# Software pipeline of the edge-attention pass (`edges1`) rescheduled on the scalar, vector and tensor engines

A Trainium2 kernel in raw Bass, reviewed for correctness before it was run.

## The reference

~~~python
import numpy as np
import jax
import jax.numpy as jnp
def _softmax(x, axis=-1):
    return jax.nn.softmax(x, axis=axis)
def _gelu(x):
    return jax.nn.gelu(x, approximate=True)
def _silu(x):
    return jax.nn.silu(x)
def _sigmoid(x):
    return jax.nn.sigmoid(x)
def _layernorm(x, axis=-1, eps=1e-05):
    m = jnp.mean(x, axis=axis, keepdims=True)
    v = jnp.var(x, axis=axis, keepdims=True)
    return (x - m) / jnp.sqrt(v + eps)
def _scatter_add(tgt, idx, src, axis=0):
    return tgt.at[idx].add(src)
def _segment_sum(src, seg, n):
    return jax.ops.segment_sum(src, seg, n)
kernel_name = 'mk_gnn_preln_d2_gnn_r64_0e9eaa'
def setup_inputs(seed: int=0):
    np.random.seed(seed)
    _w = jnp.asarray
    def _rec_inputs():
        import jax
        import jax.numpy as jnp
        _gk = jax.random.key(seed)
        x = -0.000202 + 1 * jax.random.normal(jax.random.fold_in(_gk, 1), (100000, 128), jnp.float32)
        src = jax.random.randint(jax.random.fold_in(_gk, 2), (50000,), 0, 100000, jnp.int32)
        dst = jnp.minimum((100000 * jax.random.uniform(jax.random.fold_in(_gk, 3), (50000,)) ** 2.0).astype(jnp.int32), 99999)
        _o = jnp.argsort(dst, stable=True)
        src = src[_o]
        dst = dst[_o]
        edge_attr_4 = 0.000714719 + 1.00021 * jax.random.normal(jax.random.fold_in(_gk, 11), (50000, 4), jnp.float32)
        return (x, src, dst, edge_attr_4)
    x, src, dst, edge_attr_4 = _rec_inputs()
    def _L0_gnn_setup():
        import jax, jax.numpy as jnp
        import numpy as np
        N = 50000
        E = 12500
        IN_C = 128
        OUT_C = 128
        HEADS = 8
        BASES = 4
        N_AGG = 4
        HEAD_D = OUT_C // HEADS
        def _egc_forward(x, edge_index, bases_W, comb_W, comb_b, bias):
            n = x.shape[0]
            row, col = (edge_index[0], edge_index[1])
            bases = jnp.einsum('nc,bcd->nbd', x, bases_W).reshape(n, BASES * HEAD_D)
            msgs = bases[row]
            ones_e = jnp.ones((row.shape[0],), dtype=x.dtype)
            cnt = jax.ops.segment_sum(ones_e, col, num_segments=n)
            cnt_c = jnp.maximum(cnt, 1.0)[:, None]
            loops = jnp.arange(n, dtype=row.dtype)
            row_sl = jnp.concatenate([row, loops])
            col_sl = jnp.concatenate([col, loops])
            deg = jax.ops.segment_sum(jnp.ones((row_sl.shape[0],), dtype=x.dtype), col_sl, num_segments=n)
            dinv = jnp.where(deg > 0, jax.lax.rsqrt(deg), 0.0)
            norm = dinv[row_sl] * dinv[col_sl]
            symadd = jax.ops.segment_sum(norm[:, None] * bases[row_sl], col_sl, num_segments=n)
            s = jax.ops.segment_sum(msgs, col, num_segments=n)
            mean = s / cnt_c
            mx = jax.ops.segment_max(msgs, col, num_segments=n)
            mx = jnp.where(cnt[:, None] > 0, mx, 0.0)
            mean_sq = jax.ops.segment_sum(msgs * msgs, col, num_segments=n) / cnt_c
            var = mean_sq - mean * mean
            std = jnp.sqrt(jax.nn.relu(var) + 1e-05)
            aggs = jnp.stack([a.reshape(n, BASES, HEAD_D) for a in (symadd, mean, mx, std)], axis=2)
            w = x @ comb_W + comb_b
            w = jax.nn.softmax(w.reshape(n, HEADS, BASES * N_AGG), axis=-1)
            w = w.reshape(n, HEADS, BASES, N_AGG)
            z = jnp.einsum('nhba,nbad->nhd', w, aggs).reshape(n, OUT_C)
            return z + bias
        key = jax.random.key(seed)
        k1, k2, k3, k4, k5 = jax.random.split(key, 5)
        x = jax.random.normal(k1, (N, IN_C), dtype=jnp.float32)
        edge_index = jax.random.randint(k2, (2, E), 0, N, dtype=jnp.int64)
        glorot_scale = np.sqrt(6.0 / (IN_C + HEAD_D))
        bases_W = jax.random.uniform(k3, (BASES, IN_C, HEAD_D), dtype=jnp.float32, minval=-glorot_scale, maxval=glorot_scale)
        fan = IN_C
        lim = np.sqrt(1.0 / fan)
        comb_W = jax.random.uniform(k4, (IN_C, HEADS * BASES * N_AGG), dtype=jnp.float32, minval=-lim, maxval=lim)
        comb_b = jax.random.uniform(k5, (HEADS * BASES * N_AGG,), dtype=jnp.float32, minval=-lim, maxval=lim)
        bias = jnp.zeros((OUT_C,), dtype=jnp.float32)
        return {'x': x, 'edge_index': edge_index, 'bases_W': bases_W, 'comb_W': comb_W, 'comb_b': comb_b, 'bias': bias}
    _L0_gnn_all = _L0_gnn_setup()
    _L0_gnn_in = {k: v for k, v in _L0_gnn_all.items() if k in ('bases_W', 'comb_W', 'comb_b', 'bias')}
    del _L0_gnn_all
    def _L1_gnn_setup():
        import jax, jax.numpy as jnp
        import numpy as np
        N_NODES = 50000
        N_EDGES = 12500
        HIDDEN = 128
        HEADS = 4
        HEAD_DIM = HIDDEN // HEADS
        EDGE_DIM = 4
        LN_EPS = 1e-05
        def _layer_norm(x, g, b):
            mu = jnp.mean(x, axis=-1, keepdims=True)
            var = jnp.mean(jnp.square(x - mu), axis=-1, keepdims=True)
            return (x - mu) * jax.lax.rsqrt(var + LN_EPS) * g + b
        key = jax.random.key(seed)
        ks = jax.random.split(key, 20)
        s = 0.02
        def w(k, shape):
            return jax.random.normal(k, shape, dtype=jnp.float32) * s
        return {'x': jax.random.normal(ks[0], (N_NODES, HIDDEN), dtype=jnp.float32), 'edge_index': jax.random.randint(ks[1], (2, N_EDGES), 0, N_NODES, dtype=jnp.int32), 'edge_attr': jax.random.normal(ks[2], (N_EDGES, EDGE_DIM), dtype=jnp.float32), 'ln1_g': jnp.ones((HIDDEN,), jnp.float32), 'ln1_b': jnp.zeros((HIDDEN,), jnp.float32), 'Wq': w(ks[3], (HIDDEN, HIDDEN)), 'bq': jnp.zeros((HIDDEN,), jnp.float32), 'Wk': w(ks[4], (HIDDEN, HIDDEN)), 'bk': jnp.zeros((HIDDEN,), jnp.float32), 'Wv': w(ks[5], (HIDDEN, HIDDEN)), 'bv': jnp.zeros((HIDDEN,), jnp.float32), 'We': w(ks[6], (EDGE_DIM, HIDDEN)), 'Wskip': w(ks[7], (HIDDEN, HIDDEN)), 'bskip': jnp.zeros((HIDDEN,), jnp.float32), 'Wbeta': w(ks[8], (3 * HIDDEN, 1)), 'ln2_g': jnp.ones((HIDDEN,), jnp.float32), 'ln2_b': jnp.zeros((HIDDEN,), jnp.float32), 'W1': w(ks[9], (HIDDEN, 4 * HIDDEN)), 'b1': jnp.zeros((4 * HIDDEN,), jnp.float32), 'W2': w(ks[10], (4 * HIDDEN, HIDDEN)), 'b2': jnp.zeros((HIDDEN,), jnp.float32)}
    _L1_gnn_all = _L1_gnn_setup()
    _L1_gnn_in = {k: v for k, v in _L1_gnn_all.items() if k in ('ln1_g', 'ln1_b', 'Wq', 'bq', 'Wk', 'bk', 'Wv', 'bv', 'We', 'Wskip', 'bskip', 'Wbeta', 'ln2_g', 'ln2_b', 'W1', 'b1', 'W2', 'b2')}
    del _L1_gnn_all
    return {'x': x, 'src': src, 'dst': dst, 'edge_attr_4': edge_attr_4, 'L0_gnn_bases_W': _L0_gnn_in['bases_W'], 'L0_gnn_comb_W': _L0_gnn_in['comb_W'], 'L0_gnn_comb_b': _L0_gnn_in['comb_b'], 'L0_gnn_bias': _L0_gnn_in['bias'], 'L1_gnn_ln1_g': _L1_gnn_in['ln1_g'], 'L1_gnn_ln1_b': _L1_gnn_in['ln1_b'], 'L1_gnn_Wq': _L1_gnn_in['Wq'], 'L1_gnn_bq': _L1_gnn_in['bq'], 'L1_gnn_Wk': _L1_gnn_in['Wk'], 'L1_gnn_bk': _L1_gnn_in['bk'], 'L1_gnn_Wv': _L1_gnn_in['Wv'], 'L1_gnn_bv': _L1_gnn_in['bv'], 'L1_gnn_We': _L1_gnn_in['We'], 'L1_gnn_Wskip': _L1_gnn_in['Wskip'], 'L1_gnn_bskip': _L1_gnn_in['bskip'], 'L1_gnn_Wbeta': _L1_gnn_in['Wbeta'], 'L1_gnn_ln2_g': _L1_gnn_in['ln2_g'], 'L1_gnn_ln2_b': _L1_gnn_in['ln2_b'], 'L1_gnn_W1': _L1_gnn_in['W1'], 'L1_gnn_b1': _L1_gnn_in['b1'], 'L1_gnn_W2': _L1_gnn_in['W2'], 'L1_gnn_b2': _L1_gnn_in['b2']}
def reference(x, src, dst, edge_attr_4, L0_gnn_bases_W, L0_gnn_comb_W, L0_gnn_comb_b, L0_gnn_bias, L1_gnn_ln1_g, L1_gnn_ln1_b, L1_gnn_Wq, L1_gnn_bq, L1_gnn_Wk, L1_gnn_bk, L1_gnn_Wv, L1_gnn_bv, L1_gnn_We, L1_gnn_Wskip, L1_gnn_bskip, L1_gnn_Wbeta, L1_gnn_ln2_g, L1_gnn_ln2_b, L1_gnn_W1, L1_gnn_b1, L1_gnn_W2, L1_gnn_b2):
    import jax
    import jax.numpy as jnp
    def _L0_gnn_ref(x, edge_index, bases_W, comb_W, comb_b, bias):
        import jax, jax.numpy as jnp
        import numpy as np
        N = 50000
        E = 12500
        IN_C = 128
        OUT_C = 128
        HEADS = 8
        BASES = 4
        N_AGG = 4
        HEAD_D = OUT_C // HEADS
        def _egc_forward(x, edge_index, bases_W, comb_W, comb_b, bias):
            n = x.shape[0]
            row, col = (edge_index[0], edge_index[1])
            bases = jnp.einsum('nc,bcd->nbd', x, bases_W).reshape(n, BASES * HEAD_D)
            msgs = bases[row]
            ones_e = jnp.ones((row.shape[0],), dtype=x.dtype)
            cnt = jax.ops.segment_sum(ones_e, col, num_segments=n)
            cnt_c = jnp.maximum(cnt, 1.0)[:, None]
            loops = jnp.arange(n, dtype=row.dtype)
            row_sl = jnp.concatenate([row, loops])
            col_sl = jnp.concatenate([col, loops])
            deg = jax.ops.segment_sum(jnp.ones((row_sl.shape[0],), dtype=x.dtype), col_sl, num_segments=n)
            dinv = jnp.where(deg > 0, jax.lax.rsqrt(deg), 0.0)
            norm = dinv[row_sl] * dinv[col_sl]
            symadd = jax.ops.segment_sum(norm[:, None] * bases[row_sl], col_sl, num_segments=n)
            s = jax.ops.segment_sum(msgs, col, num_segments=n)
            mean = s / cnt_c
            mx = jax.ops.segment_max(msgs, col, num_segments=n)
            mx = jnp.where(cnt[:, None] > 0, mx, 0.0)
            mean_sq = jax.ops.segment_sum(msgs * msgs, col, num_segments=n) / cnt_c
            var = mean_sq - mean * mean
            std = jnp.sqrt(jax.nn.relu(var) + 1e-05)
            aggs = jnp.stack([a.reshape(n, BASES, HEAD_D) for a in (symadd, mean, mx, std)], axis=2)
            w = x @ comb_W + comb_b
            w = jax.nn.softmax(w.reshape(n, HEADS, BASES * N_AGG), axis=-1)
            w = w.reshape(n, HEADS, BASES, N_AGG)
            z = jnp.einsum('nhba,nbad->nhd', w, aggs).reshape(n, OUT_C)
            return z + bias
        return _egc_forward(x, edge_index, bases_W, comb_W, comb_b, bias)
    def _L1_gnn_ref(x, edge_index, edge_attr, ln1_g, ln1_b, Wq, bq, Wk, bk, Wv, bv, We, Wskip, bskip, Wbeta, ln2_g, ln2_b, W1, b1, W2, b2):
        import jax, jax.numpy as jnp
        import numpy as np
        N_NODES = 50000
        N_EDGES = 12500
        HIDDEN = 128
        HEADS = 4
        HEAD_DIM = HIDDEN // HEADS
        EDGE_DIM = 4
        LN_EPS = 1e-05
        def _layer_norm(x, g, b):
            mu = jnp.mean(x, axis=-1, keepdims=True)
            var = jnp.mean(jnp.square(x - mu), axis=-1, keepdims=True)
            return (x - mu) * jax.lax.rsqrt(var + LN_EPS) * g + b
        N, Hd = x.shape
        heads, d = (HEADS, Hd // HEADS)
        src, dst = (edge_index[0], edge_index[1])
        xn = _layer_norm(x, ln1_g, ln1_b)
        q = (xn @ Wq + bq).reshape(N, heads, d)
        k = (xn @ Wk + bk).reshape(N, heads, d)
        v = (xn @ Wv + bv).reshape(N, heads, d)
        e = (edge_attr @ We).reshape(-1, heads, d)
        kj = k[src] + e
        vj = v[src] + e
        alpha = jnp.sum(q[dst] * kj, axis=-1) * (1.0 / np.sqrt(d))
        m = jax.ops.segment_max(alpha, dst, num_segments=N)
        p = jnp.exp(alpha - m[dst])
        denom = jax.ops.segment_sum(p, dst, num_segments=N)
        attn = p / (denom[dst] + 1e-16)
        out = jax.ops.segment_sum(attn[..., None] * vj, dst, num_segments=N)
        out = out.reshape(N, Hd)
        x_r = xn @ Wskip + bskip
        beta = jax.nn.sigmoid(jnp.concatenate([out, x_r, out - x_r], axis=-1) @ Wbeta)
        h = beta * x_r + (1.0 - beta) * out
        x = x + h
        x2 = _layer_norm(x, ln2_g, ln2_b)
        h2 = jax.nn.relu(x2 @ W1 + b1) @ W2 + b2
        return x + h2
    edge_index = jnp.stack([src, dst])
    h = jnp.maximum(_layernorm(x, axis=-1), 0.0)
    x = x + _L0_gnn_ref(h, edge_index, L0_gnn_bases_W, L0_gnn_comb_W, L0_gnn_comb_b, L0_gnn_bias)
    h = jnp.maximum(_layernorm(x, axis=-1), 0.0)
    x = x + _L1_gnn_ref(h, edge_index, edge_attr_4, L1_gnn_ln1_g, L1_gnn_ln1_b, L1_gnn_Wq, L1_gnn_bq, L1_gnn_Wk, L1_gnn_bk, L1_gnn_Wv, L1_gnn_bv, L1_gnn_We, L1_gnn_Wskip, L1_gnn_bskip, L1_gnn_Wbeta, L1_gnn_ln2_g, L1_gnn_ln2_b, L1_gnn_W1, L1_gnn_b1, L1_gnn_W2, L1_gnn_b2)
    return x
_drawn_inputs = setup_inputs
def setup_inputs(seed=0):
    import zlib
    import numpy as np
    out = dict(_drawn_inputs(seed))
    spreads = {'L0_gnn_bias': (0.0, 0.1),
     'L1_gnn_ln1_g': (1.0, 0.6),
     'L1_gnn_ln1_b': (0.0, 0.8),
     'L1_gnn_bq': (0.0, 0.8),
     'L1_gnn_bk': (0.0, 0.8),
     'L1_gnn_bv': (0.0, 0.442),
     'L1_gnn_bskip': (0.0, 0.282),
     'L1_gnn_ln2_g': (1.0, 0.6),
     'L1_gnn_ln2_b': (0.0, 0.8),
     'L1_gnn_b1': (0.0, 0.422),
     'L1_gnn_b2': (0.0, 0.1)}
    factors = {'edge_attr_4': 7.796,
     'L0_gnn_comb_b': 7.679,
     'L1_gnn_Wq': 8.0,
     'L1_gnn_Wk': 8.0,
     'L1_gnn_We': 7.888,
     'L1_gnn_Wbeta': 8.0}
    for name, (base, spread) in spreads.items():
        noise = np.random.default_rng([zlib.crc32(name.encode()), seed]).standard_normal(out[name].shape)
        drawn = base * np.exp(spread * noise) if base else spread * noise
        out[name] = jnp.asarray(drawn.astype(out[name].dtype))
    for name, factor in factors.items():
        out[name] = (out[name] * factor).astype(out[name].dtype)
    return out
~~~

## The kernel before

This version passed the check below.

Parts that the change does not touch are left out, as marked.

~~~python
from contextlib import ExitStack
import concourse.bass as bass
from concourse import mybir
ALU = mybir.AluOpType
ACT = mybir.ActivationFunctionType
F32 = mybir.dt.float32
F16 = mybir.dt.float16
BF16 = mybir.dt.bfloat16
I32 = mybir.dt.int32
AX_X = mybir.AxisListType.X
P = 128
TILES = 4
GROUP = P * TILES
C = 128
EPS = 1e-5
NOWHERE = 1 << 20
HUGE = 3.0e38
INV_E = 0.36787944117144233
HEADS0, BASES, AGGS = 8, 4, 4
D0 = C // HEADS0
BD = BASES * D0
MIX = BASES * AGGS
AGG_ORDER = (1, 0, 3, 2)
HEADS1 = 4
D1 = C // HEADS1
EDGE_C = 4
HID = 4 * C
def after(g, n):
    return not isinstance(g, int) or g >= n
def skewed(eng, count, *stages, peel=0, width=2):
    deepest = max(lag for _, lag in stages)
    head = width * -(-(deepest + width) // width)
# ... lines 33 to 55 left out
class Scope:
# ... lines 57 to 59 left out
    def sb(self, name, shape, dt=F32):
        return self.ctx.enter_context(self.nc.sbuf_tensor(f"{self.tag}_{name}", list(shape), dt))
    def ps(self, name, shape, dt=F32):
        return self.ctx.enter_context(self.nc.psum_tensor(f"{self.tag}_ps_{name}", list(shape), dt))
    def sem(self, name):
        self.sems.append(self.ctx.enter_context(self.nc.semaphore(f"{self.tag}_{name}")))
# ... lines 66 to 72 left out
def prepare(nc, shape, keep, dram, src, dst):
    N, E, GE, GN = shape
    HB = GN // 2
# ... lines 76 to 308 left out
def edges0(nc, shape, keep, dram, x, bases_W, comb_W, comb_b):
    N, E, GE, GN = shape
    K = 2 * TILES
    with ExitStack() as ctx:
# ... lines 313 to 424 left out
        def _(act):
            def deviation(g, slot, turn):
# ... lines 427 to 429 left out
                act.activation(aggs[0:BD, slot, 1, :], relu_var[:, :], ACT.Sqrt, bias=keep["eps"][0:BD, :]).then_inc(s_std, 1)
            def columns(g, slot, turn):
                if after(g, 2):
                    act.wait_ge(s_mix, g - 1)
                for i in range(2):
                    act.wait_ge(s_turn, 2 * g + i + 1)
                    act.activation(hT[:, slot, i, :], p_turn[:, :], ACT.Relu).then_inc(s_hT, 1)
            def roots(g, slot, turn):
                act.wait_ge(s_var, g + 1)
                act.activation(root[:, slot, :], var[:, slot, :], ACT.Sqrt, bias=keep["eps"][:, :]).then_inc(s_root, 1)
            def widen(g, slot, turn):
# ... lines 441 to 443 left out
                act.activation(wide[:, slot, :, BD:P], scale[:, slot, :].rearrange("p (j o) -> p j o", o=1).to_broadcast([P, TILES, P - BD]),
                               ACT.Copy).then_inc(s_wide, 1)
            def twins(g, slot, turn):
                act.wait_ge(s_bases, g + 1)
# ... lines 448 to 451 left out
                act.wait_ge(s_same[slot], 16 * (turn + 1))
                act.activation(barrier[BD:P, slot, :], same[BD:P, slot, :], ACT.Copy, scale=HUGE, bias=-HUGE).then_inc(s_barrier, 1)
            def mean_squares(g, slot, turn):
                act.wait_ge(s_mean, g + 1)
                if after(g, 1):
                    act.wait_ge(s_varb, g)
                act.activation(mean_sq[:, :], aggs[0:BD, slot, 0, :], ACT.Square).then_inc(s_meansq, 1)
            def normalise(g, slot, turn):
                act.wait_ge(s_shift, g + 1)
                if after(g, 2):
# ... lines 462 to 473 left out
        def _(v):
# ... lines 475 to 485 left out
            moment = Moments(v, s_moment, 3, 0)
            def row_stats(g, slot, turn):
                v.wait_ge(s_rows[slot], 128 * (turn + 1))
                if after(g, 1):
                    v.wait_ge(s_var, g)
                moment.stats(g, rows[:, slot], stats)
            def row_sums(g, slot, turn):
                moment.sums(g, stats, tmp)
            def row_means(g, slot, turn):
                if after(g, 2):
                    v.wait_ge(s_shift, g - 1)
# ... lines 497 to 500 left out
            def scales(g, slot, turn):
# ... lines 502 to 504 left out
                v.reciprocal(rstd[:, slot, :], root[:, slot, :]).then_inc(s_rstd, 1)
            def shifts(g, slot, turn):
                v.wait_ge(s_rstd, g + 1)
                v.tensor_tensor(shift[:, slot, :], lessmean[:, slot, :], rstd[:, slot, :], ALU.mult).then_inc(s_shift, 1)
# ... lines 509 to 552 left out
            def products(g, slot, turn):
# ... lines 554 to 564 left out
                v.reciprocal(inverse[:, slot, :], mixsum[:, :]).then_inc(s_inverse, 1)
            def finish(g, slot, turn):
                v.wait_ge(s_inverse, g + 1)
                v.wait_ge(s_reduced, TILES * (g + 1))
# ... lines 569 to 577 left out
        def _(pe):
            ident = keep["ident"]
            pe.wait_ge(s_ready, 1)
            pe.wait_ge(s_three, 48)
            def turns(g, slot, i):
                for k in range(TILES):
                    last = pe.transpose(p_turn[:, k * P:(k + 1) * P], normed[:, slot, i * TILES + k, :], ident[:, :])
# ... lines 585 to 590 left out
            def turn_destinations(g, slot, turn):
                pe.wait_ge(s_hT, 2 * g + 1)
                turns(g, slot, 1)
            def turn_back(g, slot, turn):
                pe.wait_ge(s_std, g + 1)
                pe.wait_ge(s_mean, g + 1)
# ... lines 597 to 601 left out
                last.then_inc(s_aggs, 1)
            def project(g, slot, turn):
                if after(g, 1):
                    pe.wait_ge(s_twin, g)
# ... lines 606 to 643 left out
def nodes0(nc, shape, keep, dram, x, bases_W, comb_W, comb_b, bias):
    N, E, GE, GN = shape
    JH = TILES * HEADS0
    with ExitStack() as ctx:
# ... lines 648 to 728 left out
        def _(pool):
# ... lines 730 to 755 left out
            def add_lone(g, slot, turn):
                pool.wait_ge(s_added, 2 * g + 2)
                pool.wait_ge(s_selfs, g + 1)
                pool.tensor_tensor(residual[:, slot, :, :].rearrange("p j (h d) -> p (j h) d", h=HEADS0),
                                   residual[:, slot, :, :].rearrange("p j (h d) -> p (j h) d", h=HEADS0), spread(lones[:, slot % 2, :], D0), ALU.add).then_inc(s_residual, 1)
            skewed(pool, GN, (scales, 0), (last_products, 3), (add, 2), (add_lone, 3), width=4)
        @block.scalar
        def _(act):
            def normalise(g, slot, turn):
                two = slot % 2
                act.wait_ge(s_shift, g + 1)
# ... lines 767 to 772 left out
            def exponent(g, slot, turn):
                act.wait_ge(s_sub, g + 1)
                act.activation(fold(mix[:, slot % 2, :, :]), fold(mix[:, slot % 2, :, :]), ACT.Exp).then_inc(s_exp, 1)
            def columns(g, slot, turn):
                if after(g, 2):
                    act.wait_ge(s_mix, g - 1)
                act.wait_ge(s_turn, g + 1)
                act.activation(hT[:, slot % 2, :], p_turn[:, :], ACT.Relu).then_inc(s_hT, 1)
            def copy_bases(g, slot, turn):
                act.wait_ge(s_mix, g + 1)
                if after(g, 4):
                    act.wait_ge(s_prod, g - 3)
                    act.wait_ge(s_prod_last, g - 3)
                act.activation(bases[:, slot, :, :], p_bases[:, :, :], ACT.Copy).then_inc(s_bases, 1)
            skewed(act, GN, (exponent, 2), (normalise, 0), (columns, 0), (copy_bases, 0), width=4)
        @block.vector
        def _(v):
# ... lines 790 to 864 left out
            def scale_sums(g, slot, turn):
# ... lines 866 to 870 left out
                v.tensor_tensor(part[:, :, :].rearrange("p j (h d) -> p (j h) d", h=HEADS0),
                                p_out[two][:, :, :].rearrange("p j (h d) -> p (j h) d", h=HEADS0), spread(selfs[:, two, :], D0), ALU.mult).then_inc(s_part, 1)
            def finish(g, slot, turn):
                two = slot % 2
                v.wait_ge(s_part, g + 1)
# ... lines 876 to 878 left out
                v.tensor_tensor(x1[:, two, :, :], part[:, :, :], residual[:, slot, :, :], ALU.add).then_inc(s_x1, 1)
            skewed(v, GN, (statistics, 0), (highest, 2), (sums, 0), (scale_sums, 5), (means, 0), (shift_down, 2), (variances, 0), (finish, 5),
                   (spread_out, 0), (weight_sums, 3), (products, 3), (more_products, 3), width=4)
        @block.tensor
        def _(pe):
            ident = keep["ident"]
            pe.wait_ge(s_ready, 1)
            pe.wait_ge(s_three, 48)
            def turns(g, slot, turn):
                pe.wait_ge(s_norm, g + 1)
                if after(g, 1):
# ... lines 890 to 892 left out
                last.then_inc(s_turn, 1)
            def project(g, slot, turn):
                two = slot % 2
                if after(g, 2):
# ... lines 897 to 905 left out
            def reduce(g, slot, turn):
# ... lines 907 to 913 left out
                last.then_inc(s_reduced, 1)
            skewed(pe, GN, (reduce, 4), (turns, 0), (project, 0), width=4)
def edges1(nc, shape, keep, dram, edge_attr, ln_g, ln_b, wts, biases, We):
    N, E, GE, GN = shape
    K = 2 * TILES
    names = ("k", "v", "q")
    with ExitStack() as ctx:
# ... lines 921 to 925 left out
        norm = m.sb("norm", [C, 2])
        w_edge = m.sb("w_edge", [TILES * EDGE_C, TILES, C])
        heads = m.sb("heads", [C, C])
        gidx = m.sb("gidx", [P, 2, K], I32)
        sidx = m.sb("sidx", [P, 2, TILES], I32)
        rows = m.sb("rows", [P, 2, K, C])
        attr = m.sb("attr", [P, 2, TILES, EDGE_C])
        same = m.sb("same", [P, 2, GROUP])
        barrier = m.sb("barrier", [P, 2, GROUP])
# ... lines 935 to 945 left out
        xT = m.sb("xT", [P, 2, 2, GROUP])
        attrT = m.sb("attrT", [TILES * EDGE_C, 2, P])
        qT = m.sb("qT", [P, 2, GROUP])
        vT = m.sb("vT", [P, 4, GROUP])
# ... lines 950 to 959 left out
        p_turn = m.ps("turn", [P, 2, GROUP])
        p_k, p_v, p_q = (m.ps(n, [P, GROUP]) for n in names)
        p_score = m.ps("score", [P, GROUP])
        p_numer = m.ps("numer", [P, TILES, C])
        p_denom = m.ps("denom", [P, TILES, C])
# ... lines 965 to 971 left out
        s_moment, s_var, s_root, s_factor, s_shift, s_norm = (m.sem(n) for n in ("moment", "var", "root", "factor", "shift", "norm"))
        s_turn, s_attrT, s_xT, s_k, s_qv, s_vq, s_qk, s_score = (m.sem(n) for n in ("turn", "attrT", "xT", "k", "qv", "vq", "qk", "score"))
        s_attrp, s_barrier, s_top, s_fade, s_prob, s_faded = (m.sem(n) for n in ("attrp", "barrier", "top", "fade", "prob", "faded"))
        s_pv, s_scan, s_back, s_inv, s_out = (m.sem(n) for n in ("pv", "scan", "back", "inv", "out"))
        s_den, s_tail = m.sem("den"), m.sem("tail")
# ... lines 977 to 982 left out
        def _(sp):
# ... lines 984 to 989 left out
            for j in range(TILES):
                sp.dma_start(w_edge[j * EDGE_C:(j + 1) * EDGE_C, j, :], We).then_inc(s_weights, 16)
            def load(g, slot, turn):
                if after(g, 2):
                    sp.wait_ge(s_attrp, g - 1)
                    sp.sem_inc(s_go, 1)
                if not isinstance(g, int) or g < full:
# ... lines 997 to 1005 left out
                sp.dma_start(same[:, slot, :], dram["same"][bass.ds(g, 1), :].to_broadcast([P, GROUP])).then_inc(s_same[slot], 16)
            skewed(sp, GE, (load, 0), peel=2)
        @block.gpsimd
        def _(pool):
# ... lines 1010 to 1016 left out
                pool.sem_inc(s_issue, 1)
                for k in range(K):
                    pool.indirect_dma_start(rows[:, slot, k, :], None, dram["x1"], bass.IndirectOffsetOnAxis(ap=gidx[:, slot, k:k + 1], axis=0)).then_inc(s_rows[slot], 16)
            def scatter(g, slot, turn):
                turn, slot = turn * 2 + slot // 2, slot % 2
                if after(g, 2):
                    pool.wait_ge(s_scatter[slot], 64 * turn)
                    pool.sem_inc(s_issue, 1)
                pool.tensor_copy(sidx[:, slot, :].rearrange("p (k o) -> p k o", o=1), index_of(keep, GE, (2, 3), g)).then_inc(s_sidx, 1)
                pool.wait_ge(s_sidx, g + 1)
                pool.wait_ge(s_out, g + 1)
                pool.sem_inc(s_issue, 1)
                for k in range(TILES):
                    pool.indirect_dma_start(dram["attended"], bass.IndirectOffsetOnAxis(ap=sidx[:, slot, k:k + 1], axis=0), outrow[:, slot, k, :], None,
                                            bounds_check=N - 1, oob_is_err=False).then_inc(s_scatter[slot], 16)
            skewed(pool, GE, (gather, 0), (scatter, 5), width=4)
            for i in range(2):
                pool.wait_ge(s_scatter[i], 64 * (GE // 2))
        @block.scalar
        def _(act):
            def roots(g, slot, turn):
                slot %= 2
                act.wait_ge(s_var, g + 1)
                if after(g, 2):
                    act.wait_ge(s_factor, g - 1)
                act.activation(root[:, slot, :], spreads[:, slot, :], ACT.Sqrt).then_inc(s_root, 1)
            def normalise(g, slot, turn):
                slot %= 2
                act.wait_ge(s_shift, g + 1)
                if after(g, 2):
                    act.wait_ge(s_turn, g - 1)
                for k in range(K):
                    last = act.activation(normed[:, slot, k, :], rectified[:, slot, k, :], ACT.Identity,
                                          scale=factor[:, slot, k:k + 1], bias=shift[:, slot, k:k + 1])
                last.then_inc(s_norm, 1)
            def barriers(g, slot, turn):
                turn, slot = turn * 2 + slot // 2, slot % 2
                act.wait_ge(s_same[slot], 16 * (turn + 1))
                if after(g, 2):
                    act.wait_ge(s_fade, 2 * (g - 1))
                act.activation(barrier[:, slot, :], same[:, slot, :], ACT.Copy, scale=HUGE, bias=-HUGE).then_inc(s_barrier, 1)
            def columns(g, slot, turn):
                slot %= 2
                if after(g, 2):
                    act.wait_ge(s_qv, g - 1)
                act.wait_ge(s_attrp, g + 1)
                act.activation(attrT[:, slot, :], p_k[0:TILES * EDGE_C, 0:P], ACT.Copy).then_inc(s_attrT, 1)
                act.wait_ge(s_turn, g + 1)
                act.activation(xT[:, slot, :, :], p_turn[:, :, :], ACT.Copy).then_inc(s_xT, 1)
            def query_value(g, slot, turn):
                if after(g, 2):
                    act.wait_ge(s_qk, g - 1)
                if after(g, 4):
                    act.wait_ge(s_pv, g - 3)
                act.wait_ge(s_qv, g + 1)
                act.activation(qT[:, slot % 2, :], p_q[:, :], ACT.Identity, bias=bias[:, 2:3])
                act.activation(vT[:, slot, :], p_v[:, :], ACT.Identity, bias=bias[:, 1:2]).then_inc(s_vq, 1)
            def exponents(g, slot, turn):
                slot %= 2
                act.wait_ge(s_fade, 2 * g + 2)
                act.activation(prob[:, slot, :], prob[:, slot, :], ACT.Exp).then_inc(s_prob, 1)
                act.activation(fade2[:, slot, :], fade2[:, slot, :], ACT.Exp).then_inc(s_faded, 1)
            act.wait_ge(s_bias, 1)
            skewed(act, GE, (columns, 2), (barriers, 2), (query_value, 2), (roots, 1), (normalise, 1), (exponents, 3), width=4)
        @block.vector
        def _(v):
            v.memset(w_edge[:, :, :], 0.0)
            v.memset(attr[:, :, :, :], 0.0).then_inc(s_zero, 1)
            v.memset(heads[:, :], 0.0).then_inc(s_const, 1)
            v.memset(top[:, 0, 0:1], 0.0)
            v.wait_ge(s_const, 1)
            for h in range(HEADS1):
                last = v.memset(heads[h * D1:(h + 1) * D1, h * D1:(h + 1) * D1], float(D1) ** -0.5)
            last.then_inc(s_const, 1)
            v.wait_ge(s_weights, 16 * n_load)
            last = v.tensor_scalar(fold(weight[:, :, :]), fold(raw[:, :, :]), norm[:, 0:1], None, ALU.mult)
            last.then_inc(s_ready, 1)
            v.wait_ge(s_ready, 2)
            v.tensor_tensor(bias[:, :], bias_raw[:, :], p_score[:, 0:3], ALU.add).then_inc(s_bias, 1)
            moment, rest_of = Moments(v, s_moment, 8, 0), Moments(v, s_moment, 8, 4)
            def row_stats(g, slot, turn):
                turn, slot = turn * 2 + slot // 2, slot % 2
                v.wait_ge(s_rows[slot], 128 * (turn + 1))
                if after(g, 1):
                    v.wait_ge(s_moment, 8 * g)
                moment.stats(g, rows[:, slot], stats)
            def row_sums(g, slot, turn):
                moment.sums(g, stats, tmp)
            def row_means(g, slot, turn):
                moment.mean(g, tmp, mean[:, :], 0.5)
            def rectify(g, slot, turn):
                slot %= 2
                if after(g, 2):
                    v.wait_ge(s_norm, g - 1)
                v.wait_ge(s_moment, 8 * g + 3)
                moment.variance(tmp, var[:, :])
                for k in range(K):
                    last = v.tensor_scalar(rectified[:, slot, k, :], rows[:, slot, k, :], mean[:, k:k + 1], 0.0, ALU.subtract, ALU.max)
                last.then_inc(s_moment, 1)
            def rectified_stats(g, slot, turn):
                v.wait_ge(s_moment, 8 * g + 4)
                v.tensor_scalar(floor[:, :], var[:, :], EPS, EPS, ALU.add, ALU.mult)
                rest_of.stats(g, rectified[:, slot % 2], stats2)
            def rectified_sums(g, slot, turn):
                rest_of.sums(g, stats2, tmp2)
            def rectified_means(g, slot, turn):
                if after(g, 2):
                    v.wait_ge(s_shift, g - 1)
                rest_of.mean(g, tmp2, lessmean2[:, slot % 2, :], -0.5)
            def rectified_variances(g, slot, turn):
                v.wait_ge(s_moment, 8 * g + 7)
                rest_of.variance(tmp2, var2[:, :]).then_inc(s_moment, 1)
            def both_spreads(g, slot, turn):
                v.wait_ge(s_moment, 8 * g + 8)
                v.tensor_tensor(spreads[:, slot % 2, :], floor[:, :], var2[:, :], ALU.add).then_inc(s_var, 1)
            def factors(g, slot, turn):
                slot %= 2
                v.wait_ge(s_root, g + 1)
                if after(g, 2):
                    v.wait_ge(s_norm, g - 1)
                v.reciprocal(factor[:, slot, :], root[:, slot, :]).then_inc(s_factor, 1)
            def shifts(g, slot, turn):
                slot %= 2
                v.wait_ge(s_factor, g + 1)
                v.tensor_tensor(shift[:, slot, :], lessmean2[:, slot, :], factor[:, slot, :], ALU.mult).then_inc(s_shift, 1)
            def score(g, slot, turn):
                slot %= 2
                v.wait_ge(s_k, g + 1)
                v.wait_ge(s_vq, g + 1)
                if after(g, 2):
                    v.wait_ge(s_score, g - 1)
                v.scalar_tensor_tensor(out=qk[:, slot, :], in0=p_k[:, :], scalar=bias[:, 0:1], in1=qT[:, slot, :],
                                       op0=ALU.add, op1=ALU.mult).then_inc(s_qk, 1)
            def running_top(g, slot, turn):
                slot %= 2
                first = isinstance(g, int) and g == 0
                v.wait_ge(s_score, g + 1)
                v.wait_ge(s_barrier, g + 1)
                if not first:
                    v.tensor_copy(top[:, slot, 0:1], top[:, 1 - slot, GROUP:GROUP + 1])
                v.tensor_tensor_scan(top[:, slot, 1:GROUP + 1], barrier[:, slot, :], p_score[:, :],
                                     0.0 if first else top[:, 1 - slot, GROUP:GROUP + 1], ALU.add, ALU.max).then_inc(s_top, 1)
            def fades(g, slot, turn):
                slot %= 2
                v.wait_ge(s_top, g + 1)
                v.tensor_tensor(fade[:, :], top[:, slot, 0:GROUP], barrier[:, slot, :], ALU.add).then_inc(s_fade, 1)
                v.tensor_tensor(prob[:, slot, :], p_score[:, :], top[:, slot, 1:GROUP + 1], ALU.subtract)
                v.wait_ge(s_fade, 2 * g + 1)
                v.tensor_tensor(fade2[:, slot, :], fade[:, :], top[:, slot, 1:GROUP + 1], ALU.subtract).then_inc(s_fade, 1)
            def accumulate(g, slot, turn):
                four, slot = slot, slot % 2
                def carry(tile):
                    return 0.0 if isinstance(g, int) and g == 0 else tile[:, 1 - slot, GROUP - 1:GROUP]
                v.wait_ge(s_prob, g + 1)
                v.tensor_tensor(pv[:, :], prob[:, slot, :], vT[:, four, :], ALU.mult).then_inc(s_pv, 1)
                v.wait_ge(s_faded, g + 1)
                v.tensor_tensor_scan(denom[:, slot, :], fade2[:, slot, :], prob[:, slot, :], carry(denom), ALU.mult, ALU.add)
                v.wait_ge(s_pv, g + 1)
                v.tensor_tensor_scan(numer[:, slot, :], fade2[:, slot, :], pv[:, :], carry(numer), ALU.mult, ALU.add).then_inc(s_scan, 1)
            def denominators(g, slot, turn):
                v.wait_ge(s_back, g + 1)
                if after(g, 1):
                    v.wait_ge(s_out, g)
                v.tensor_scalar(inverse[:, :].rearrange("p (j h) -> p j h", j=TILES), p_denom[:, :, 0:C:D1], 1e-16, None, ALU.add).then_inc(s_den, 1)
            def inverses(g, slot, turn):
                v.wait_ge(s_den, 2 * g + 1)
                v.reciprocal(inverse[:, :], inverse[:, :]).then_inc(s_den, 1)
            def finish(g, slot, turn):
                turn, slot = turn * 2 + slot // 2, slot % 2
                v.wait_ge(s_den, 2 * g + 2)
                if after(g, 2):
                    v.wait_ge(s_scatter[slot], 64 * turn)
                v.tensor_tensor(outrow[:, slot, :, :].rearrange("p j (h d) -> p (j h) d", h=HEADS1),
                                p_numer[:, :, :].rearrange("p j (h d) -> p (j h) d", h=HEADS1), spread(inverse[:, :], D1), ALU.mult).then_inc(s_out, 1)
            skewed(v, GE, (row_stats, 1), (denominators, 5), (row_sums, 1), (running_top, 3), (row_means, 1), (inverses, 5), (rectify, 1),
                   (rectified_stats, 1), (finish, 5), (rectified_sums, 1), (fades, 3), (rectified_means, 1), (accumulate, 4),
                   (rectified_variances, 1), (score, 2), (both_spreads, 1), (factors, 1), (shifts, 1), width=4)
        @block.tensor
        def _(pe):
            ident = keep["ident"]
            pe.wait_ge(s_weights, 16 * n_load)
            for i in range(3):
                last = pe.matmul(p_score[:, i:i + 1], raw[:, i, :], norm[:, 1:2], start=True, stop=True)
            last.then_inc(s_ready, 1)
            pe.wait_ge(s_ready, 2)
            pe.wait_ge(s_const, 2)
            pe.wait_ge(s_bias, 1)
            def scores(g, slot, turn):
                slot %= 2
                pe.wait_ge(s_qk, g + 1)
                if after(g, 1):
                    pe.wait_ge(s_fade, 2 * g)
                pe.matmul(p_score[:, :], heads[:, :], qk[:, slot, :], start=True, stop=True).then_inc(s_score, 1)
            def turn_back(g, slot, turn):
                slot %= 2
                pe.wait_ge(s_scan, g + 1)
                if after(g, 1):
                    pe.wait_ge(s_out, g)
                for j in range(TILES):
                    pe.transpose(p_numer[:, j, :], numer[:, slot, j * P:(j + 1) * P], ident[:, :])
                    last = pe.transpose(p_denom[:, j, :], denom[:, slot, j * P:(j + 1) * P], ident[:, :])
                last.then_inc(s_back, 1)
            def turns(g, slot, turn):
                turn, slot = turn * 2 + slot // 2, slot % 2
                if after(g, 1):
                    pe.wait_ge(s_qk, g)
                if isinstance(g, int) and g == full and tail_dmas:
                    pe.wait_ge(s_tail, 16 * tail_dmas)
                elif not isinstance(g, int) or g < full:
                    pe.wait_ge(s_attr[slot], 16 * (turn + 1))
                pe.transpose(p_k[0:TILES * EDGE_C, 0:P], fold(attr[:, slot, :, :]), ident[:, :]).then_inc(s_attrp, 1)
                pe.wait_ge(s_norm, g + 1)
                if after(g, 1):
                    pe.wait_ge(s_xT, g)
                for k in range(K):
                    last = pe.transpose(p_turn[:, k // TILES, (k % TILES) * P:(k % TILES + 1) * P], normed[:, slot, k, :], ident[:, :])
                last.then_inc(s_turn, 1)
            def project(g, slot, turn):
                slot %= 2
                pe.wait_ge(s_attrT, g + 1)
                pe.wait_ge(s_xT, g + 1)
                if after(g, 1):
                    pe.wait_ge(s_qk, g)
                    pe.wait_ge(s_vq, g)
                for i, bank in enumerate((p_k, p_v)):
                    pe.matmul(bank[:, :], weight[:, i, :], xT[:, slot, 0, :], start=True, stop=False)
                    for j in range(TILES):
                        last = pe.matmul(bank[:, j * P:(j + 1) * P], w_edge[:, j, :], attrT[:, slot, :], start=False, stop=(j == TILES - 1))
                last.then_inc(s_k, 1)
                pe.matmul(p_q[:, :], weight[:, 2, :], xT[:, slot, 1, :], start=True, stop=True).then_inc(s_qv, 1)
            skewed(pe, GE, (scores, 3), (turn_back, 5), (turns, 2), (project, 2), peel=2, width=4)
def nodes1(nc, shape, keep, dram, prm, out):
    N, E, GE, GN = shape
    CH = HID // P
    with ExitStack() as ctx:
        m = Scope(nc, ctx, "n1")
        skip_raw = m.sb("skip_raw", [C, C])
        w_skip = m.sb("w_skip", [C, C + 1])
        skip_row = m.sb("skip_row", [1, C])
        b_skip = m.sb("b_skip", [1, C + 1])
        norm = m.sb("norm", [C, 4])
        beta_rows = m.sb("beta_rows", [P, 3, C])
        beta_out = m.sb("beta_out", [P, C])
        beta_skip = m.sb("beta_skip", [P, C])
        scratch = m.sb("scratch", [P, 2, C])
        w1_raw = m.sb("w1_raw", [C, HID])
        w1 = m.sb("w1", [C, HID])
        b1_raw = m.sb("b1_raw", [P, CH])
        b1 = m.sb("b1", [P, CH])
        w2 = m.sb("w2", [P, CH, C])
        b2_row = m.sb("b2_row", [1, C])
        rest = m.sb("rest", [1, 2, C + 1])
        skip_parts = m.sb("skip_parts", [1, 3, 2, C + 1], BF16)
        b2_parts = m.sb("b2_parts", [1, 3, TILES, C], BF16)
        skip_three = m.sb("skip_three", [3, 2 * (C + 1)], BF16)
        b2_three = m.sb("b2_three", [3, TILES * C], BF16)
        ones = m.sb("ones", [3, P], BF16)
        half = m.sb("half", [P, 2 * TILES])
        base = m.sb("base", [P, TILES])
        rows = m.sb("rows", [P, 4, TILES, C])
        attended = m.sb("attended", [P, 4, TILES, C])
        stats = [m.sb(f"stats{i}", [P, TILES, 6]) for i in range(3)]
        tmp = [m.sb(f"tmp{i}", [P, 4, TILES]) for i in range(3)]
        mean, var, var2 = (m.sb(n, [P, 2, TILES]) for n in ("mean", "var", "var2"))
        lessmean2, lessmean3, var3 = (m.sb(n, [P, 2, TILES]) for n in ("lessmean2", "lessmean3", "var3"))
        spreads = m.sb("spreads", [P, 2, 2 * TILES])
        scales = m.sb("scales", [P, 2, 2 * TILES])
        shift2, shift3, scale3 = (m.sb(n, [P, 2, TILES]) for n in ("shift2", "shift3", "scale3"))
        rectified = m.sb("rectified", [P, 2, TILES, C])
        normed = m.sb("normed", [P, 2, TILES, C])
        xT = m.sb("xT", [P, 2, GROUP])
        weighed = m.sb("weighed", [P, 2, TILES, C])
        h1 = m.sb("h1", [P, 2, TILES, C])
        logit = m.sb("logit", [P, 2, TILES])
        gate = m.sb("gate", [P, 2, TILES])
        beta = m.sb("beta", [P, TILES])
# ... lines 1293 to 1322 left out
        def _(sp):
# ... lines 1324 to 1354 left out
            def store(g, slot, turn):
# ... lines 1356 to 1358 left out
                sp.dma_start(target, result[0:n, slot % 2, :, :]).then_inc(s_store[slot % 2], 16)
            skewed(sp, GN, (load, 0), (store, 8), peel=2, width=4)
            for i in range(2):
                sp.wait_ge(s_store[i], 16 * (GN // 2))
        @block.gpsimd
        def _(pool):
# ... lines 1365 to 1398 left out
            def add(g, slot, turn):
# ... lines 1400 to 1402 left out
                pool.tensor_tensor(residual[:, slot, :, :], rows[:, slot, :, :], inner[:, slot, :, :], ALU.add).then_inc(s_residual, 1)
            skewed(pool, GN, (gates, 2), (weigh, 1), (first_norm, 1), (scale, 0), (scale_inner, 3), (add, 2), width=4)
        @block.scalar
        def _(act):
# ... lines 1407 to 1415 left out
            def columns3(g, slot, turn):
                if after(g, 2):
                    act.wait_ge(s_up, CH * (g - 1))
                act.wait_ge(s_turn3, g + 1)
                act.activation(x3T[:, slot % 2, :], p_turn3[:, :], ACT.Copy).then_inc(s_x3T, 1)
            def relu(g, k):
                if after(g, 1):
# ... lines 1423 to 1425 left out
            def relus_first(g, slot, turn):
                relu(g, 0)
                relu(g, 1)
            def normalise(g, slot, turn):
                slot %= 2
                act.wait_ge(s_shift2, g + 1)
# ... lines 1432 to 1436 left out
                last.then_inc(s_norm, 1)
            def columns(g, slot, turn):
                if after(g, 2):
                    act.wait_ge(s_skip, g - 1)
                act.wait_ge(s_turn, g + 1)
                act.activation(xT[:, slot % 2, :], p_turn[:, :], ACT.Copy).then_inc(s_xT, 1)
            def relu_third(g, slot, turn):
                relu(g, 2)
            def relu_last(g, slot, turn):
                relu(g, 3)
            act.wait_ge(s_ready, 1)
            skewed(act, GN, (relus_first, 5), (columns, 1), (normalise3, 4), (relu_third, 5), (columns3, 4), (relu_last, 5), (normalise, 0), width=4)
        @block.vector
        def _(v):
# ... lines 1451 to 1475 left out
            moment, rest_of, moment3 = Moments(v, s_moment, 8, 0), Moments(v, s_moment, 8, 4), Moments(v, s_moment3, 4, 0)
            def row_stats(g, slot, turn):
                v.wait_ge(s_rows[slot], 16 * (turn + 1))
                if after(g, 1):
                    v.wait_ge(s_moment, 8 * g)
                moment.stats(g, rows[:, slot], stats[0])
            def row_sums(g, slot, turn):
                moment.sums(g, stats[0], tmp[0])
            def row_means(g, slot, turn):
                if after(g, 2):
                    v.wait_ge(s_shift2, g - 1)
                moment.mean(g, tmp[0], mean[:, slot % 2, :], 0.5)
            def rectify(g, slot, turn):
                two = slot % 2
                if after(g, 2):
# ... lines 1491 to 1496 left out
                last.then_inc(s_moment, 1)
            def rectified_stats(g, slot, turn):
                two = slot % 2
                v.wait_ge(s_moment, 8 * g + 4)
                v.tensor_scalar(spreads[:, two, 0:TILES], var[:, two, :], EPS, None, ALU.add)
                rest_of.stats(g, rectified[:, two], stats[1])
            def rectified_sums(g, slot, turn):
                rest_of.sums(g, stats[1], tmp[1])
            def rectified_means(g, slot, turn):
                rest_of.mean(g, tmp[1], lessmean2[:, slot % 2, :], -0.5)
            def rectified_variances(g, slot, turn):
                v.wait_ge(s_moment, 8 * g + 7)
                rest_of.variance(tmp[1], var2[:, slot % 2, :]).then_inc(s_moment, 1)
            def both_spreads(g, slot, turn):
                two = slot % 2
                v.wait_ge(s_moment, 8 * g + 8)
# ... lines 1513 to 1518 left out
            def logits(g, slot, turn):
# ... lines 1520 to 1524 left out
                v.tensor_tensor(by_bank(differ[:, :, :]), skip_tiles(slice(0, C)), by_bank(attended[:, slot, :, :]), ALU.subtract).then_inc(s_blend, 1)
            def finish(g, slot, turn):
                two = slot % 2
                v.wait_ge(s_down, CH * (g + 1))
# ... lines 1529 to 1566 left out
            def inner_spreads(g, slot, turn):
                v.wait_ge(s_moment3, 4 * g + 4)
                v.tensor_scalar(var3[:, slot % 2, :], var3[:, slot % 2, :], EPS, None, ALU.add).then_inc(s_var3, 1)
            skewed(v, GN, (own_logits, 2), (row_stats, 0), (logits, 2), (row_sums, 0), (inner_stats, 3), (row_means, 0),
                   (rectify, 0), (inner_sums, 3), (rectified_stats, 0), (inner_means, 3), (betas, 2), (rectified_sums, 0), (inverted, 2),
                   (inner_variances, 3), (rectified_means, 0), (blends, 2), (rectified_variances, 0), (inner_spreads, 3), (finish, 6), (inners, 2),
                   (both_spreads, 0), width=4)
        @block.tensor
        def _(pe):
# ... lines 1576 to 1609 left out
            def down_second(g, slot, turn):
                down(g, slot, 1)
            def turns(g, slot, turn):
                pe.wait_ge(s_norm, g + 1)
                if after(g, 1):
# ... lines 1615 to 1634 left out
def build(nc, a, out):
    N, E = a["x"].shape[0], a["src"].shape[0]
    GE, GN = -(-E // GROUP), -(-N // GROUP)
    assert N % TILES == 0 and GE % 2 == 0 and GN % 2 == 0 and GE <= P and GN <= 2 * P
    shape = (N, E, GE, GN)
    dram = {name: nc.dram_tensor(name, dims, F32).ap() for name, dims in (
        ("mixed", (GN * GROUP, C)), ("attended", (GN * GROUP, C)), ("x1", (GN * GROUP, C)),
        ("same", (GE, GROUP)), ("factor", (GE, 2, GROUP)), ("dinv", (GN * GROUP, 1)))}
    with ExitStack() as ctx:
        def sb(name, dims, dt=F32):
            return ctx.enter_context(nc.sbuf_tensor(name, dims, dt))
# ... lines 1646 to 1655 left out
def kernel(**inputs):
# ... lines 1657 to 1661 left out
    for name, value in inputs.items():
        array = np.ascontiguousarray(value)
        arrays[f"in_{name}"] = array
        views[name] = nc.dram_tensor(f"in_{name}", array.shape, mybir.dt.from_np(array.dtype), kind="ExternalInput").ap()
    out = nc.dram_tensor("out_x", tuple(inputs["x"].shape), F32, kind="ExternalOutput").ap()
# ... lines 1667 to 1670 left out
~~~

## The change

The change reschedules the three compute engines of `edges1` so that each finds its operands ready when it reaches them. The edge-attribute transpose and its copy out of `p_k` become stages of their own (`turn_attributes`, `attributes`), so the large node transposes no longer sit behind the release of `p_k`. `score` moves from lag 2 to lag 3, `query_value` runs after the next group's `normalise`, and the vector engine's stages are interleaved anew. Arithmetic, buffers and semaphores stay the same.

~~~diff
--- before.py
+++ after.py
@@ -1058,12 +1058,13 @@
             def columns(g, slot, turn):
                 slot %= 2
                 if after(g, 2):
                     act.wait_ge(s_qv, g - 1)
-                act.wait_ge(s_attrp, g + 1)
-                act.activation(attrT[:, slot, :], p_k[0:TILES * EDGE_C, 0:P], ACT.Copy).then_inc(s_attrT, 1)
                 act.wait_ge(s_turn, g + 1)
                 act.activation(xT[:, slot, :, :], p_turn[:, :, :], ACT.Copy).then_inc(s_xT, 1)
+            def attributes(g, slot, turn):
+                act.wait_ge(s_attrp, g + 1)
+                act.activation(attrT[:, slot % 2, :], p_k[0:TILES * EDGE_C, 0:P], ACT.Copy).then_inc(s_attrT, 1)
             def query_value(g, slot, turn):
                 if after(g, 2):
                     act.wait_ge(s_qk, g - 1)
                 if after(g, 4):
@@ -1076,9 +1077,9 @@
                 act.wait_ge(s_fade, 2 * g + 2)
                 act.activation(prob[:, slot, :], prob[:, slot, :], ACT.Exp).then_inc(s_prob, 1)
                 act.activation(fade2[:, slot, :], fade2[:, slot, :], ACT.Exp).then_inc(s_faded, 1)
             act.wait_ge(s_bias, 1)
-            skewed(act, GE, (columns, 2), (barriers, 2), (query_value, 2), (roots, 1), (normalise, 1), (exponents, 3), width=4)
+            skewed(act, GE, (columns, 2), (attributes, 2), (barriers, 2), (roots, 1), (normalise, 1), (query_value, 2), (exponents, 3), width=4)
         @block.vector
         def _(v):
             v.memset(w_edge[:, :, :], 0.0)
             v.memset(attr[:, :, :, :], 0.0).then_inc(s_zero, 1)
@@ -1187,11 +1188,11 @@
                 if after(g, 2):
                     v.wait_ge(s_scatter[slot], 64 * turn)
                 v.tensor_tensor(outrow[:, slot, :, :].rearrange("p j (h d) -> p (j h) d", h=HEADS1),
                                 p_numer[:, :, :].rearrange("p j (h d) -> p (j h) d", h=HEADS1), spread(inverse[:, :], D1), ALU.mult).then_inc(s_out, 1)
-            skewed(v, GE, (row_stats, 1), (denominators, 5), (row_sums, 1), (running_top, 3), (row_means, 1), (inverses, 5), (rectify, 1),
-                   (rectified_stats, 1), (finish, 5), (rectified_sums, 1), (fades, 3), (rectified_means, 1), (accumulate, 4),
-                   (rectified_variances, 1), (score, 2), (both_spreads, 1), (factors, 1), (shifts, 1), width=4)
+            skewed(v, GE, (row_stats, 1), (denominators, 5), (score, 3), (row_sums, 1), (inverses, 5), (row_means, 1), (rectify, 1),
+                   (running_top, 3), (rectified_stats, 1), (finish, 5), (rectified_sums, 1), (fades, 3), (rectified_means, 1),
+                   (rectified_variances, 1), (both_spreads, 1), (accumulate, 4), (factors, 1), (shifts, 1), width=4)
         @block.tensor
         def _(pe):
             ident = keep["ident"]
             pe.wait_ge(s_weights, 16 * n_load)
@@ -1215,17 +1216,19 @@
                 for j in range(TILES):
                     pe.transpose(p_numer[:, j, :], numer[:, slot, j * P:(j + 1) * P], ident[:, :])
                     last = pe.transpose(p_denom[:, j, :], denom[:, slot, j * P:(j + 1) * P], ident[:, :])
                 last.then_inc(s_back, 1)
-            def turns(g, slot, turn):
+            def turn_attributes(g, slot, turn):
                 turn, slot = turn * 2 + slot // 2, slot % 2
                 if after(g, 1):
                     pe.wait_ge(s_qk, g)
                 if isinstance(g, int) and g == full and tail_dmas:
                     pe.wait_ge(s_tail, 16 * tail_dmas)
                 elif not isinstance(g, int) or g < full:
                     pe.wait_ge(s_attr[slot], 16 * (turn + 1))
                 pe.transpose(p_k[0:TILES * EDGE_C, 0:P], fold(attr[:, slot, :, :]), ident[:, :]).then_inc(s_attrp, 1)
+            def turns(g, slot, turn):
+                slot %= 2
                 pe.wait_ge(s_norm, g + 1)
                 if after(g, 1):
                     pe.wait_ge(s_xT, g)
                 for k in range(K):
@@ -1243,9 +1246,9 @@
                     for j in range(TILES):
                         last = pe.matmul(bank[:, j * P:(j + 1) * P], w_edge[:, j, :], attrT[:, slot, :], start=False, stop=(j == TILES - 1))
                 last.then_inc(s_k, 1)
                 pe.matmul(p_q[:, :], weight[:, 2, :], xT[:, slot, 1, :], start=True, stop=True).then_inc(s_qv, 1)
-            skewed(pe, GE, (scores, 3), (turn_back, 5), (turns, 2), (project, 2), peel=2, width=4)
+            skewed(pe, GE, (turns, 2), (scores, 3), (turn_back, 5), (turn_attributes, 2), (project, 2), peel=2, width=4)
 def nodes1(nc, shape, keep, dram, prm, out):
     N, E, GE, GN = shape
     CH = HID // P
     with ExitStack() as ctx:
~~~

## The check

The check is the build for the chip, then a run in the instruction-level simulator with its race detector on. The run must end, and the outputs must be finite and agree with the reference within bounds. The ways it can end:

A. it passes
B. a data race: two accesses to the same memory (SBUF, PSUM or DRAM) that nothing orders, a PSUM bank conflict among them
C. a semaphore race: a wait that different increments can meet, or an increment or clear that is not ordered with a wait and can change what the wait sees
D. deadlock or hang: instructions wait on each other for ever, whether the build finds the cycle, the simulator stops, or the run times out
E. NaN or inf turns up in an output or on the way
F. wrong values: finite, but they differ from the reference by more than the check allows
G. a read of memory that was never written or still holds another tile's data, or an access out of bounds
H. the build refuses the kernel: no space, an operand or instruction that the hardware rules do not allow, or a check of the builder such as low-precision accumulation
I. the chip stops the program with an error

## The review, before the run

The body of `skewed` is left out. Its rule can be read from use: in trip t each stage runs on group t − lag, in listed order. `running_top` and `fades` share lag 3, and `fades` waits for the `s_top` of the same group, so reverse order could never have worked.

**Buffers**
- `attrT`: `attributes(g)` has lost its own `s_qv` wait. `columns(g)` runs just before it on the same engine and still has `act.wait_ge(s_qv, g - 1)`, which covers `project(g-2)`. Safe.
- `p_k`: `turn_attributes(g)` waits for `s_qk >= g`, so `score(g-1)` has read the bank. `project(g)` waits for `s_attrT >= g+1`, so the copy out is done. Safe.
- `p_turn`: `turns(g)` waits for `s_norm >= g+1` and `s_xT >= g`. `slot %= 2` still picks the right `normed` slot. Safe.
- `p_v`, `p_q`: `project` waits for `s_vq >= g`. Safe.
- `qT` (2 slots) is guarded by `s_qk >= g-1`, and `vT` (4 slots) by `s_pv >= g-3`. Safe.
- `qk` is guarded by `s_score >= g-1`, and `p_score` by `s_fade >= 2g`. Safe.
- `prob`, `fade2`: `accumulate(g-2)` is in trip g+2 and `fades(g)` in trip g+3, on one engine, and `fades(g)` waits for `s_top >= g+1`, which `running_top(g)`, later than `accumulate(g-2)` on that engine, raises. Safe.
- Carries of `numer` and `denom`: `denominators(g-1)` waits for `s_back`, which follows `s_scan`, before `accumulate(g)` in the same trip. Safe.

**Counts.** Each semaphore still gets the same number of increments per group. No threshold changed and no shape or operand changed, so build rules and numerics should be as before.

**Order of waits between engines.** The skill's architecture page says that each engine has its own instruction stream and meets the others only through semaphores. Within a stream, a blocked wait therefore holds every later stage.

- Scalar engine: `columns(t-2)` needs `turns(t-2)`, which is now first on the tensor engine. `attributes(t-2)` needs `turn_attributes(t-2)`. `query_value(t-2)` needs `project(t-2)`, which needs only the first two scalar stages of that trip and older work. No cycle here.
- Vector against tensor: this is the place that deserves the least trust.
  - The vector list begins `(row_stats, 1), (denominators, 5), (score, 3)`.
  - The tensor list begins `(turns, 2), (scores, 3), (turn_back, 5)`.

Trip t = 5 in numbers:
- Vector runs `row_stats(4)`, then `denominators(0)`, which executes `v.wait_ge(s_back, g + 1)`, that is `s_back >= 1`. Only `turn_back(0)` raises it.
- Tensor runs `turns(3)`, then `scores(2)`, which executes `pe.wait_ge(s_qk, g + 1)`, that is `s_qk >= 3`. `turn_back(0)` comes after it.
- `s_qk` is raised only by `score`. `score(0)` ran in vector trip 3 and `score(1)` in trip 4, so it stands at 2. The third increment is `score(2)`, in vector trip 5 after `denominators(0)`.

The cycle is therefore `denominators(0)` → `turn_back(0)` → behind `scores(2)` → `score(2)` → behind `denominators(0)`. Neither wait is under an `after` guard.

In the old order `score` had lag 2, so `score(2)` ran in vector trip 4 and no cycle existed. Moving it to lag 3 behind `denominators` removed that slack.

GE is ceil(50000/512) = 98, so trip 5 is reached. With `width=4` and a deepest lag of 5, `head` is 12, so trip 5 appears to lie in the unrolled head. The other engines then starve: `exponents(2)` waits for `s_fade >= 6`, and `scatter(0)` waits for `s_out >= 1`.

No unordered access was found in trips 0 to 4, so nothing should be reported earlier. Listing `score` ahead of `denominators`, or `turn_back` ahead of `scores`, would break the cycle. The remaining doubt is the unseen body of `skewed`.

Chances: A 3%, B 2%, C 1%, D 92%, E 0.5%, F 0.5%, G 0.5%, H 0.3%, I 0.2%.

Forecast: D

## The result

The version deadlocked.

~~~text
DeadlockException: Deadlock detected!
simulate(): machine quiescent with 7 timeline(s) still parked — deadlock:
  core 0 I-5694: parked on SemWait { wait: SyncWait { sync_type: semaphore, id: 238, ant_name: Some("e1_attrp"), wait_mode: sem_ge_reg, wait_value: None, wait_reg: Some("SP_tmp_5677") }, receive_overhead_ns: 0 }
  core 0 I-5898: parked on SemWait { wait: SyncWait { sync_type: semaphore, id: 248, ant_name: Some("e1_out"), wait_mode: sem_ge_imm, wait_value: Some(1), wait_reg: None }, receive_overhead_ns: 8 }
  core 0 I-6747: parked on SemWait { wait: SyncWait { sync_type: semaphore, id: 238, ant_name: Some("e1_attrp"), wait_mode: sem_ge_imm, wait_value: Some(4), wait_reg: None }, receive_overhead_ns: 8 }
  core 0 I-6749: parked on DeviceAcquire { device: Engine { engine: Activation, component: WAIT_STAGE }, role: OTHER, parts: DeviceParts { mask: 65535, mode: 0 } }
  core 0 I-7386: parked on SemWait { wait: SyncWait { sync_type: semaphore, id: 246, ant_name: Some("e1_back"), wait_mode: sem_ge_imm, wait_value: Some(1), wait_reg: None }, receive_overhead_ns: 7 }
  core 0 I-7389: parked on DeviceAcquire { device: Engine { engine: DVE, component: WAIT_STAGE }, role: OTHER, parts: DeviceParts { mask: 65535, mode: 0 } }
  core 0 I-8872: parked on SemWait { wait: SyncWait { sync_type: semaphore, id: 236, ant_name: Some("e1_qk"), wait_mode: sem_ge_imm, wait_value: Some(3), wait_reg: None }, receive_overhead_ns: 12 }
  Core 0: DVE waits for PE, PE waits for DVE.
  The program has branches, so an instruction said to be still to come may never run.
  Core 0: DVE is stuck at I-7386 (TensorScalarPtr, kernel.py:1181): e1_back (Sem246) is 0 and must be >= 1. PE I-8882 (Matmult, kernel.py:1218) would add 1, but comes 9 instructions after I-8872, where PE is stuck; 17 more instructions would add to it.
  Core 0: PE is stuck at I-8872 (EventSemaphore, just before kernel.py:1210): e1_qk (Sem236) is 2 and must be >= 3. DVE I-7390 (TensorScalarPtr, kernel.py:1149) would add 1, but comes 2 instructions after I-7386, where DVE is stuck; 15 more instructions would add to it.
  Core 0: PL is stuck at I-5898 (EventSemaphore, just before kernel.py:1030): e1_out (Sem248) is 0 and must be >= 1. DVE I-7426 (TensorTensor, kernel.py:1190) would add 1, but comes 31 instructions after I-7386, where DVE is stuck; 17 more instructions would add to it.
[cut]
~~~

## The repair

A later version passed the same check. Against the failing version:

~~~diff
--- before.py
+++ after.py
@@ -1241,19 +1241,19 @@
                 if after(g, 1):
                     pe.wait_ge(s_qk, g)
                     pe.wait_ge(s_vq, g)
                 for i, bank in enumerate((p_k, p_v)):
                     pe.matmul(bank[:, :], weight[:, i, :], xT[:, slot, 0, :], start=True, stop=False)
                     for j in range(TILES):
                         last = pe.matmul(bank[:, j * P:(j + 1) * P], w_edge[:, j, :], attrT[:, slot, :], start=False, stop=(j == TILES - 1))
                 last.then_inc(s_k, 1)
                 pe.matmul(p_q[:, :], weight[:, 2, :], xT[:, slot, 1, :], start=True, stop=True).then_inc(s_qv, 1)
-            skewed(pe, GE, (turns, 2), (scores, 3), (turn_back, 5), (turn_attributes, 2), (project, 2), peel=2, width=4)
+            skewed(pe, GE, (turn_back, 5), (turns, 2), (scores, 3), (turn_attributes, 2), (project, 2), peel=2, width=4)
 def nodes1(nc, shape, keep, dram, prm, out):
     N, E, GE, GN = shape
     CH = HID // P
     with ExitStack() as ctx:
         m = Scope(nc, ctx, "n1")
         skip_raw = m.sb("skip_raw", [C, C])
         w_skip = m.sb("w_skip", [C, C + 1])
         skip_row = m.sb("skip_row", [1, C])
         b_skip = m.sb("b_skip", [1, C + 1])
~~~

## Why

**The fault.** Two of the three reordered stage lists together demand opposite orders for the same pair of handshakes. The vector list begins `(row_stats, 1), (denominators, 5), (score, 3)`. The tensor list begins `(turns, 2), (scores, 3), (turn_back, 5)`. In trip t a stage handles group t − lag, in listed order. Trip 5 is the first in which `denominators` and `turn_back`, both of lag 5, run.

**Code order in trip 5.**
- Vector: `row_stats(4)`, then `denominators(0)`, then `score(2)`.
- Tensor: `turns(3)`, then `scores(2)`, then `turn_back(0)`.

`denominators(0)` executes `v.wait_ge(s_back, g + 1)`, so it needs 1. Only `turn_back` raises `s_back`, and `turn_back(0)` stands behind `scores(2)`.

`scores(2)` executes `pe.wait_ge(s_qk, g + 1)`, so it needs 3. Only `score` raises `s_qk`. `score(0)` ran in vector trip 3 and `score(1)` in trip 4, which makes 2. The third increment is `score(2)`, behind `denominators(0)`. Neither wait has an `after` guard.

**The tool's message.** It reports exactly these values.
- DVE is stuck where "e1_back (Sem246) is 0 and must be >= 1".
- PE is stuck where "e1_qk (Sem236) is 2 and must be >= 3".
- The missing `e1_back` increment comes 9 instructions after PE's stop, and the missing `e1_qk` increment comes 2 instructions after DVE's.

`turn_attributes(3)` also waits for `s_qk >= 3` in trip 5. The message places PE just before kernel.py:1210. Counting back from the diff's line numbers, that is the matmul of `scores`.

The other parked engines are followers. Scalar waits for `e1_attrp >= 4`, which is `attributes(3)`. Its producer, `turn_attributes(3)`, stands after `turn_back(0)` on the tensor engine. Gpsimd waits for `e1_out >= 1`, which `finish(0)` would raise after `denominators(0)`. SP's `e1_attrp` threshold is in a register, so its group is not printed.

**Why the earlier version ran.** The tensor engine already listed `scores` before `turn_back`. But `score` had lag 2, so `score(2)` ran in vector trip 4, before `denominators(0)` was reached in trip 5. Moving `score` to lag 3 and listing it after `denominators` removed that one trip of slack.

**The repair.** It changes one line, the tensor list, to `(turn_back, 5), (turns, 2), (scores, 3), (turn_attributes, 2), (project, 2)`.

In trip 5 `turn_back(0)` now comes first and needs only `s_scan >= 1`. `accumulate(0)` raises that in vector trip 4. `s_back` reaches 1, `denominators(0)` passes, `score(2)` raises `s_qk` to 3, and `scores(2)` proceeds.

Later trips follow the same pattern. `turn_back(g)` also waits for `s_out >= g`, which `finish(g-1)` raises one vector trip earlier. This cures the cycle: no wait was dropped or lowered, and the later version passed the same check.

What matters is that `turn_back` now precedes `scores`. Its place ahead of `turns` does not seem to be needed, since `turns(3)` depends only on trip 4 work of the vector and scalar engines and on `s_xT >= 3`, raised by `columns(2)` in trip 4. That variant is not run. Listing `score` ahead of `denominators` on the vector engine should also break the cycle, not run.

The split into `turn_attributes` and `attributes`, the new scalar order and the move of `turns` to the front have no part in the cycle. The first two stay in the passing version; there `turns` still precedes `scores` but follows `turn_back`.

**Not settled.** The body of `skewed` is not printed. The rule used here rests on its calls, and the tool's instruction order agrees with it.

## On a chip

Yes: the vector and tensor engines would wait on each other for ever, and the run would hang until the execution timeout. This rests on the Trainium skill's page "Debugging Trainium Hangs", which names an unsatisfiable set of semaphore waits as a cause of hangs, and on the order of the waits in the code; no chip run is shown.

## The review in hindsight

The review was right in letter, place and numbers. The deciding step was to lay the two lists side by side for trip 5 and count `s_qk`: "`score(0)` ran in vector trip 3 and `score(1)` in trip 4, so it stands at 2." The tool printed the same 2 against 3 and 0 against 1. One of the two cures it named, "`turn_back` ahead of `scores`", is what the repair does.

Two details were wrong. "The other engines then starve: `exponents(2)` waits for `s_fade >= 6`" assumed that the scalar engine gets that far in trip 5. Its list has `(attributes, 2)` ahead of `(exponents, 3)`, and `attributes(3)` needs `s_attrp >= 4`. `turn_attributes(3)`, which would raise it, stands after the stuck `scores(2)` on the tensor engine. The scalar engine stops there, as the parked wait for `e1_attrp` at 4 shows. The review also said that `project(t-2)` "needs only the first two scalar stages of that trip and older work"; it waits for `s_qk >= t-2` as well, which `score(t-3)` now raises in the same trip.

## What to carry to other kernels

When a stage's lag or its place in an engine's list changes, write out one full trip for each pair of engines that signal each other, starting with the first trip in which the deepest stage runs. For every wait, check that its producer is in an earlier trip, or stands ahead of anything that needs the waiter's engine to move on. A producer moved one lag later can turn a slack of one trip into a same-trip handshake, and two such handshakes listed in opposite orders can deadlock even though every semaphore count still balances.
